# A change to a kernel

A Trainium2 kernel in raw Bass. Each change is traced through the code before it is run; then its result is given, and at the end why.

## The kernel

This version passes the check below. Parts that the changes do not touch are left out, as marked.

~~~python
from contextlib import ExitStack
import concourse.bass as bass
from concourse import mybir
P = 128
F32 = mybir.dt.float32
BF16 = mybir.dt.bfloat16
I32 = mybir.dt.int32
ALU = mybir.AluOpType
ACT = mybir.ActivationFunctionType
AX = mybir.AxisListType
EPS = 1e-5
D = 128
TILE = 128
TPC = 4
CHUNK = TILE * TPC
CPG = 4
TPG = TPC * CPG
GROUP = CHUNK * CPG
TNODES = 128
TNODES_BITS = 7
WIN = 80
TWIN = 24
WPB = 4
NK = P // TPC
SPAN = 1 << 13
def take(eng, sem, n=1):
    eng.wait_ge(sem, n)
    eng.sem_inc(sem, -n)
def flat(ap):
    return ap.rearrange("p a b -> p (a b)")
def over(ap, like, n):
    return ap.rearrange("p (o n) -> p o n", o=1).to_broadcast([P, like, n])
def each(ap, inner):
    p, n = ap.shape
    return ap.rearrange("p (n o) -> p n o", o=1).to_broadcast([p, n, inner])
def gnn_kernel(nc, x, src, dst, etype, norm, weight, w_comp, loop_w, h_bias,
               theta, phi, fc1, g0, b0, g1, b1, out):
    N = x.shape[0]
    E = src.shape[0]
    R, B = w_comp.shape
    NW = (N + TNODES - 1) // TNODES
    NXW = (N + WIN - 1) // WIN
    NTW = (N + TWIN - 1) // TWIN
    LASTN = N - (NW - 1) * TNODES
    NBU = (NW + WPB - 1) // WPB
    NWP = NBU * WPB
    NG = (E + GROUP - 1) // GROUP
    NCH = NG * CPG
    NB = (NG * TPG + P - 1) // P
    FULLB = E // (P * TILE)
    LROWS = E // TILE - FULLB * P
    LEDGE = E % TILE
    LASTC = E - (NCH - 1) * CHUNK
    ZW = B * TWIN
    EB = NB * TILE
    EVEN, ODD = NG - NG // 2, NG // 2
    assert NG % 2 == 1 and NBU % 2 == 1 and NW % 2 == 1
    assert 0 < LASTC <= CHUNK and FULLB == NB - 1 and LEDGE and NW > (NBU - 1) * WPB
    assert TPC * R == P and NW == NG
    ctx = ExitStack()
    def sb(name, shape, dt=F32):
        return ctx.enter_context(nc.sbuf_tensor(name, shape, dt))
    def sem(name):
        return ctx.enter_context(nc.semaphore(name))
    with ctx:
        atab = nc.dram_tensor("atab", [NWP * TNODES, 3 * D], BF16, kind="Internal").ap()
        btab = nc.dram_tensor("btab", [NWP * TNODES, D], F32, kind="Internal").ap()
        digits_d = nc.dram_tensor("digits_d", [2, NB * P * TILE], BF16, kind="Internal").ap()
        bounds_d = nc.dram_tensor("bounds_d", [NB, NK], I32, kind="Internal").ap()
        pairs_d = nc.dram_tensor("pairs_d", [NB, P // 2], I32, kind="Internal").ap()
        reaches_d = nc.dram_tensor("reaches_d", [NB, P], I32, kind="Internal").ap()
        wide_d = nc.dram_tensor("wide_d", [NB, P // TPG], I32, kind="Internal").ap()
        spill = nc.dram_tensor("spill", [NG, P, GROUP], F32, kind="Internal").ap()
        X = sb("X", [P, NWP, D])
        ACC = sb("ACC", [P, NWP * TNODES])
        iota_w = sb("iota_w", [P, TNODES])
        win_off0 = sb("win_off0", [P, NTW + 1])
        win_off = sb("win_off", [P, NXW + 1])
        node_col = sb("node_col", [P, NXW + 1])
        iota_h = sb("iota_h", [P, NW])
        ident = sb("ident", [P, P])
        identb = sb("identb", [P, P], BF16)
# ... lines 83 to 88 left out
        normT = sb("normT", [P, NB * P])
        hiT = sb("hiT", [P, NB * P])
        loT = sb("loT", [P, NB * P])
        bounds = sb("bounds", [1, NB * NK], I32)
        pairs = sb("pairs", [1, NB * P // 2], I32)
        reaches = sb("reaches", [1, NB * P], I32)
        wide = sb("wide", [1, NB * P // TPG], I32)
        ix = sb("ix", [P, 2, TPG], I32)
        G = sb("G", [P, 2, TPG, D])
        ohx = sb("ohx", [P, TPC, WIN])
        ohT = sb("ohT", [P, 2, CHUNK], BF16)
        ohTx = sb("ohTx", [P, CHUNK], BF16)
        oh_lo = sb("oh_lo", [P, 2, TPC, TNODES], BF16)
        oh_hi = sb("oh_hi", [P, 2, TPC, NW], BF16)
        small = sb("small", [P, 64])
        theta_s = sb("theta_s", [P, D])
        phi_s = sb("phi_s", [P, D])
        fc1_s = sb("fc1_s", [P, D])
        thph = sb("thph", [P, 2 * D])
        fc1T = sb("fc1T", [P, D])
        fc1sT = sb("fc1sT", [P, D])
        shift3 = sb("shift3", [96, TPC, D], BF16)
        diag = sb("diag", [P, D])
        diag_t = sb("diag_t", [P, D])
        loop_s = sb("loop_s", [P, D])
        bn_in = sb("bn_in", [P, 5])
        stats = sb("stats", [P, NCH, 6])
        ln_st = sb("ln_st", [P, NWP, 6])
        ln_mv = sb("ln_mv", [P, NWP, 2])
        ln_r = sb("ln_r", [P, NWP])
        rcnt = sb("rcnt", [P, NWP])
        xn = sb("xn", [P, 2, WPB * D])
        xT = sb("xT", [P, 2, WPB * D])
        bst = sb("bst", [P, 2, WPB * D])
        resid = sb("resid", [P, WPB * D])
        BIG_N = 15 * 1024
        BIG = sb("BIG", [P, BIG_N])
        at = [0]
        def part(n):
            at[0] += n
            assert at[0] <= BIG_N
            return BIG[:, at[0] - n:at[0]]
        stage = part(2 * GROUP).rearrange("p (s n) -> p s n", s=2)
        R2 = part(CPG * CHUNK).rearrange("p (s q d) -> p s q d", s=CPG, q=TPC)
        oh3 = part(GROUP)
        digits = oh3[0:2, :].bitcast(BF16).rearrange("p (s n) -> p s n", s=2)
        oh3 = oh3[:, 0:CPG * TPC * WIN].rearrange("p (s q n) -> p s q n", s=CPG, q=TPC)
        ast = part(WPB * 3 * D).bitcast(BF16).rearrange("p (s w a d) -> p s w a d", s=2, w=WPB, a=3)
        aw = part(CPG * 3 * D // 2).bitcast(BF16).rearrange("p (s a d) -> p s a d", s=CPG, a=3)
        dst_g = part(2 * TPG).rearrange("p (s t) -> p s t", s=2)
        awx = part(3 * D // 2).bitcast(BF16).rearrange("p (a d) -> p a d", a=3)
        hot = G[:, :, :, :].rearrange("p s t d -> p s (t d)")
        at[0] = 0
        coef = part(NB * P * B).rearrange("p (b t k) -> p b t k", b=NB, k=B)
        soh = part(CPG * TPC * ZW).rearrange("p (s q k n) -> p s q k n", s=CPG, q=TPC, k=B)
        zs = part(2 * TPC * ZW).rearrange("p (s q k n) -> p s q k n", s=2, q=TPC, k=B)
        sohx = part(ZW).rearrange("p (k n) -> p k n", k=B)
        zsx = part(ZW).rearrange("p (k n) -> p k n", k=B)
        gx = part(D)
        basis = part(B * D).rearrange("p (k f) -> p k f", k=B)
        rel_oh = part(NB * TILE).bitcast(BF16).rearrange("p (s n) -> p s n", s=2)
        typ_b = part(NB * TILE // 2).bitcast(BF16).rearrange("p (b e) -> p b e", b=NB)
        typ_s = flat(zs[:, :, :, :, :].rearrange("p s q k n -> p s (q k n)"))[:, 0:NB * TILE].bitcast(BF16)\
            .rearrange("p (s n) -> p s n", s=2)
        wbd = part(TPC * B)
        wbd_r = part(TPC * B)
        wbd_p = part(3 * TPC * B // 2).bitcast(BF16).rearrange("p (a n) -> p a n", a=3)
        sel = part(P).bitcast(BF16).rearrange("p (s n) -> p s n", s=2)
        p_int = part(2).bitcast(I32)
        xf, accf = flat(X[:, :, :]), ACC[:, :]
        def rows(of, k, dt=F32):
            v = of[:, EB * k:EB * (k + 1)]
            return (v if dt is F32 else v.bitcast(dt)).rearrange("p (b e) -> p b e", b=NB)
        r_src, r_typ, r_dst = (rows(xf, k, I32) for k in range(3))
        r_nrm, f_src, f_rel0, f_rel = (rows(xf, k) for k in range(3, 7))
        f_hi, f_lo, f_dst, f_min = (rows(accf, k) for k in range(4))
        a_hi, i_rel, i_hi = (rows(accf, k, I32) for k in range(4, 7))
        digs = flat(bst[:, :, :])
        dig_hi, dig_lo = (digs[:, k * EB // 2:(k + 1) * EB // 2].bitcast(BF16).rearrange("p (b e) -> p b e", b=NB)
                          for k in range(2))
        t_min, t_max, t_base, t_first = (part(NB) for _ in range(4))
        c_min, c_max = (part(NK)[0:NB, :] for _ in range(2))
        c_ext = part(2 * NK)[0:NB, :].bitcast(I32)
        c_win = part(NK)[0:NB, :].bitcast(I32)
        c_tile, e_min, e_ext = (xT[0:NB, 0, P * k:P * (k + 1)] for k in range(3))
        e_int = xn[0:NB, 0, 0:2 * P].bitcast(I32)
        e_reach = xn[0:NB, 0, 2 * P:3 * P].bitcast(I32)
        e_wide = xn[0:NB, 0, 3 * P:3 * P + P // TPG].bitcast(I32)
        e_pair = xn[0:NB, 1, 0:P // 2].bitcast(mybir.dt.int16)
        PS = ctx.enter_context(nc.psum_tensor("PS", [P, 8, 512], F32))
        const_done = sem("const_done")
        pads_set = sem("pads_set")
        x_in = sem("x_in")
        edges_in = {v: sem(f"{v}_rows_in") for v in ("src", "dst", "typ", "norm")}
        wcomp_in = sem("wcomp_in")
        wbd_zero = sem("wbd_zero")
        wts_in = sem("wts_in")
        dve_self = sem("dve_self")
        act_self = sem("act_self")
        pool_self = sem("pool_self")
        src_rows = sem("src_rows")
        rel0_rows = sem("rel0_rows")
        rel_rows = sem("rel_rows")
        hi_rows = sem("hi_rows")
        lo_rows = sem("lo_rows")
        typ_rows = sem("typ_rows")
        coef_consts = sem("coef_consts")
        sel_ready = sem("sel_ready")
        typ_s_ready = sem("typ_s_ready")
        typ_s_free = sem("typ_s_free")
        typ_ps = sem("typ_ps")
        rel_oh_ready = sem("rel_oh_ready")
        coef_ps = sem("coef_ps")
        coef_free = sem("coef_free")
        rows_used = sem("rows_used")
        acc_zero = sem("acc_zero")
        group_in = sem("group_in")
        setup_out = sem("setup_out")
        rows_out = sem("rows_out")
        minmax = sem("minmax")
        minmax_T = sem("minmax_T")
        base_rows = sem("base_rows")
        base_T = sem("base_T")
        bnd_in = sem("bnd_in")
        rows_T = sem("rows_T")
        cols_ready = sem("cols_ready")
        wT_ps = sem("wT_ps")
        wT_done = sem("wT_done")
        xwin_ready = sem("xwin_ready")
        xwT_ps = sem("xwT_ps")
        xwT_ready = sem("xwT_ready")
        loop_ps = sem("loop_ps")
        loop_done = sem("loop_done")
        z_ready = sem("z_ready")
        z_copied = sem("z_copied")
        zx_ready = sem("zx_ready")
        sums_done = sem("sums_done")
        zx_copied = sem("zx_copied")
        ix_ready = sem("ix_ready")
        ix_free = sem("ix_free")
        gathered = [sem(f"gathered{i}") for i in range(2 * CPG)]
        g_free = sem("g_free")
        oh_ready = sem("oh_ready")
        oh_free = sem("oh_free")
        seg_ready = sem("seg_ready")
        seg_free = sem("seg_free")
        ohx_ready = sem("ohx_ready")
        segx_ready = sem("segx_ready")
        added = sem("added")
        cnt_oh = sem("cnt_oh")
        cnt_done = sem("cnt_done")
        ticks = {e: sem(f"tick_{e}") for e in ("pe", "act", "sp", "pool", "dve")}
        accw_ready = sem("accw_ready")
        accw_ps = sem("accw_ps")
        sums_turned = sem("sums_turned")
        accw_used = sem("accw_used")
        var_ready = sem("var_ready")
        sd_ready = sem("sd_ready")
        xn_ready = sem("xn_ready")
        xn_kept = sem("xn_kept")
        xn_free = sem("xn_free")
        nT_ps = sem("nT_ps")
        nT_ready = sem("nT_ready")
        a_ps = sem("a_ps")
        b_ps = sem("b_ps")
        b_copied = sem("b_copied")
        a_split = sem("a_split")
        ast_ready = sem("ast_ready")
        bst_ready = sem("bst_ready")
        ast_out = [sem("ast_out0"), sem("ast_out1")]
        bst_out = [sem("bst_out0"), sem("bst_out1")]
        tabs_done = sem("tabs_done")
        dig_in = [sem("dig_in0"), sem("dig_in1")]
        dig_free = sem("dig_free")
        aw_in = [sem(f"aw_in{k}") for k in range(CPG)]
        aw_free = sem("aw_free")
# ... lines 265 to 294 left out
        def reached(eng, name, s, value):
            eng.wait_ge(s, value)
            eng.sem_inc(ticks[name], 1)
        def by_pairs(eng, n, body):
            body(0, 0, 0)
            body(1, 1, 0)
            with eng.Fori(1, n // 2) as i:
                body(2 * i, 0, i)
                body(2 * i + 1, 1, i)
            body(n - 1, 0, n // 2)
        def first_use(use):
            return isinstance(use, int) and use == 0
        def last(i, n):
            return isinstance(i, int) and i == n - 1
        def after(g, h, use, k):
            if k + 1 < CPG:
                return g, h, use, k + 1
            if last(g, NG):
                return None
            return g + 1, 1 - h, use + h, 0
        def reach_of(eng, c):
            return eng.value_load(bounds[0:1, bass.ds(c, 1)], min_val=SPAN, max_val=SPAN * (NXW + 1) - 1)
        def pair_of(eng, t):
            v = eng.value_load(pairs[0:1, bass.ds(t // 2, 1)], min_val=0, max_val=(N - 1) * ((1 << 16) + 1))
            return tuple(nc.s_assert_within(b, 0, N - 1, skip_runtime_bounds_check_because="it is a node")
                         for b in (v % (1 << 16), v // (1 << 16)))
        def tile_windows(eng, g, body, before):
            with eng.If(eng.value_load(wide[0:1, bass.ds(g, 1)], min_val=0, max_val=NTW) >= 1):
                before()
                with eng.Fori(0, TPG) as j:
                    reach = eng.value_load(reaches[0:1, bass.ds(TPG * g + j, 1)], min_val=SPAN, max_val=SPAN * (NTW + 1) - 1)
                    body(j, reach)
        def least_dst(eng, reach):
            return nc.s_assert_within(reach % SPAN, 0, N - 1, skip_runtime_bounds_check_because="it is a node")
        def further_windows(eng, reach, body):
            with eng.If(reach >= 2 * SPAN):
                with eng.Fori(1, reach // SPAN) as i:
                    body(i)
        def win(t, w):
            return t[:, bass.ds(w, 1), :].rearrange("p o d -> p (o d)")
        block = ctx.enter_context(nc.Block())
        @block.sync
        def _(sp):
# ... lines 338 to 364 left out
            sp.wait_ge(rows_used, 1)
            sp.dma_start(X[:, 0:NW - 1, :], x[0:(NW - 1) * TNODES, :].rearrange("(w p) d -> p w d", p=P)).then_inc(x_in, 16)
            sp.dma_start(X[0:LASTN, NW - 1, :], x[(NW - 1) * TNODES:N, :]).then_inc(x_in, 16)
            def store_tables(u, s, use):
                rows_u = bass.ds(u * (WPB * TNODES), WPB * TNODES)
                take(sp, bst_ready)
                sp.dma_start(btab[rows_u, :].rearrange("(w p) d -> p w d", p=P),
                             bst[:, s, :].rearrange("p (w d) -> p w d", w=WPB)).then_inc(bst_out[s], 16)
                take(sp, ast_ready)
                sp.dma_start(atab[rows_u, :].rearrange("(w p) n -> p w n", p=P),
                             ast[:, s, :, :, :].rearrange("p w a d -> p w (a d)")).then_inc(ast_out[s], 16)
# ... lines 376 to 380 left out
            def load_digits(g, h):
                take(sp, dig_free)
                sp.dma_start(digits[:, h, :], digits_d[:, bass.ds(g * GROUP, GROUP)]).then_inc(dig_in[h], 16)
# ... lines 384 to 391 left out
                    def further(i):
                        take(sp, awx_free)
                        at_w = nc.s_assert_within(base + i * WIN, 0, N - 1, skip_runtime_bounds_check_because="no window starts past the greatest dst")
                        sp.dma_start(awx[0:WIN].rearrange("p a d -> p (a d)"), atab[bass.ds(at_w, WIN), :]).then_inc(awx_in, 16)
# ... lines 396 to 400 left out
            def load_e(g, h, use):
                take(sp, st_free)
                sp.dma_start(stage[:, h, :], spill[bass.ds(g, 1), :, :].rearrange("o p n -> (o p) n")).then_inc(st_in[h], 16)
# ... lines 404 to 407 left out
            def store_out(u, s, use):
                take(sp, res_ready)
                r = xn[:, s, :].rearrange("p (w d) -> p w d", w=WPB)
                if last(u, NBU):
                    full = NW - 1 - WPB * u
                    if full:
                        sp.dma_start(out[u * WPB * TNODES:(NW - 1) * TNODES, :].rearrange("(w p) d -> p w d", p=P),
                                     r[:, 0:full, :]).then_inc(res_out[s], 16)
                    sp.dma_start(out[(NW - 1) * TNODES:N, :], r[0:LASTN, full, :]).then_inc(res_out[s], 16)
                    sp.wait_ge(res_out[s], 16 * (use + 1 + (full > 0)))
                else:
                    sp.dma_start(out[bass.ds(u * (WPB * TNODES), WPB * TNODES), :].rearrange("(w p) d -> p w d", p=P), r)\
                      .then_inc(res_out[s], 16)
            by_pairs(sp, NBU, store_out)
            sp.wait_ge(res_out[1], 16 * (NBU // 2))
        @block.gpsimd
        def _(pool):
# ... lines 425 to 432 left out
            nc.gpsimd.affine_select(out=ident[:, :], in_=ident[:, :], compare_op=ALU.not_equal, fill=1.0, base=0,
                                    pattern=[[-1, P]], channel_multiplier=1).then_inc(const_done, 1)
            for t, step, n, cm in ((iota_w, 1, TNODES, 0), (win_off, WIN, NXW + 1, 0), (win_off0, TWIN, NTW + 1, 0), (node_col, WIN, NXW + 1, 1), (iota_h, 1, NW, 0)):
                nc.gpsimd.iota(t[:, :], pattern=[[step, n]], base=0, channel_multiplier=cm,
                               allow_small_or_imprecise_dtypes=True).then_inc(const_done, 1)
# ... lines 438 to 454 left out
            def zero_sums():
                pool.wait_ge(rows_used, 1)
                nc.gpsimd.memset(ACC[:, :], 0.0).then_inc(acc_zero, 1)
            gathers(x, zero_sums)
            def keep(u, s, use):
                take(pool, xn_kept)
                nc.gpsimd.tensor_copy(flat(X[:, bass.ds(u * WPB, WPB), :]), xn[:, s, :]).then_inc(xn_free, 1)
# ... lines 462 to 466 left out
            def one_hots(g, h, use):
                nc.gpsimd.tensor_copy(dst_g[:, h, :], dstT[:, bass.ds(TPG * g, TPG)]).then_inc(pool_self, 1)
                take(pool, pool_self)
                for k in range(CPG):
                    take(pool, oh_free)
                    for q in range(TPC):
                        t = TPC * k + q
                        ins = nc.gpsimd.tensor_scalar(oh3[:, k, q, :], iota_w[:, 0:WIN], dst_g[:, h, t:t + 1], None, ALU.is_equal)
                    ins.then_inc(oh_ready, 1)
            by_pairs(pool, NG, one_hots)
        @block.tensor
        def _(pe):
            pe.wait_ge(const_done, 9)
            arrays = iter(range(6))
            def to_columns(f):
                k = next(arrays)
                if k >= 3:
                    pe.wait_ge(cols_ready, k - 2)
                for b in range(NB):
                    mm = pe.transpose(PS[:, 2 + 2 * (k % 3) + b // 4, (b % 4) * P:(b % 4 + 1) * P], f[:, b, :], ident[:, :])
                mm.then_inc(rows_T, 1)
# ... lines 488 to 508 left out
            def spread_types(s):
                take(pe, sel_ready)
                pe.matmul(PS[:, 2 * s, :], sel[:, s, :], typ_b[:, 0:4, :], start=True, stop=True)
                pe.matmul(PS[:, 2 * s + 1, 0:(NB - 4) * TILE], sel[:, s, :], typ_b[:, 4:NB, :], start=True, stop=True).then_inc(typ_ps, 1)
            def look_up_coef(s):
                take(pe, coef_free)
                take(pe, rel_oh_ready)
                for b in range(NB):
                    for a in range(3):
                        mm = pe.matmul(PS[:, 4 + s, b * TPC * B:(b + 1) * TPC * B], rel_oh[:, s, b * TILE:(b + 1) * TILE],
                                       wbd_p[:, a, :], start=(a == 0), stop=(a == 2), skip_group_check=True)
                mm.then_inc(coef_ps, 1)
# ... lines 521 to 531 left out
            def scaled_sums(g, h, use, k):
                reached(pe, "pe", gathered[CPG * h + k], 16 * TPC * (use + 1))
                if k == CPG - 1:
                    pe.sem_inc(ix_free, 1)
                take(pe, oh_ready)
                for q in range(TPC):
                    mm = pe.matmul(PS[:, 2 * (k % 2) + q // 2, (q % 2) * ZW:(q % 2 + 1) * ZW], G[:, h, TPC * k + q, :],
                                   soh[:, k, q, :, :].rearrange("p k n -> p (k n)"), start=True, stop=True)
                mm.then_inc(z_ready, 1)
            def add_messages(g, h, use):
                def whole_group():
                    for k in range(CPG):
                        reached(pe, "pe", gathered[CPG * h + k], 16 * TPC * (use + 1))
                    pe.sem_inc(group_in, 1)
                def tile(j, reach):
                    def further(i):
                        take(pe, ohx_ready)
                        pe.matmul(PS[:, 6, 0:ZW], gx, sohx.rearrange("p k n -> p (k n)"), start=True, stop=True).then_inc(zx_ready, 1)
                        take(pe, zx_copied)
                        for b in range(B):
                            mm = pe.matmul(PS[:, 6, ZW:ZW + TWIN], basis[:, b, :], zsx[:, b, :], start=(b == 0), stop=(b == B - 1))
                        mm.then_inc(segx_ready, 1)
                    further_windows(pe, reach, further)
                tile_windows(pe, g, tile, whole_group)
                for k in range(CPG):
# ... lines 557 to 561 left out
                    for b in range(B):
                        mm = pe.matmul(PS[:, 4 + k % 2, 0:TPC * TWIN], basis[:, b, :], zs[:, k % 2, :, b, :],
                                       start=(b == 0), stop=(b == B - 1))
                    mm.then_inc(seg_ready, 1)
# ... lines 566 to 574 left out
            def turn_sums(u, s, use):
                take(pe, accw_ready)
                take(pe, accw_used)
                for w in range(WPB):
                    mm = pe.transpose(PS[:, s, w * D:(w + 1) * D], xT[:, s, w * D:(w + 1) * D], ident[:, :])
                mm.then_inc(sums_turned, 1)
            by_pairs(pe, NBU, turn_sums)
            def node_tables(u, s, use):
                take(pe, xn_ready)
                for w in range(WPB):
                    mm = pe.transpose(PS[:, 2 + s, w * D:(w + 1) * D], xn[:, s, w * D:(w + 1) * D], ident[:, :])
                mm.then_inc(nT_ps, 1)
                take(pe, nT_ready)
                for half, bank, free, full in ((0, 4 + s, a_split, a_ps), (1, 6 + s, b_copied, b_ps)):
                    take(pe, free)
                    for w in range(WPB):
                        mm = pe.matmul(PS[:, bank, w * D:(w + 1) * D], xT[:, s, w * D:(w + 1) * D],
                                       thph[:, half * D:(half + 1) * D], start=(w == 0), stop=(w == WPB - 1), skip_group_check=True)
                    mm.then_inc(full, 1)
            by_pairs(pe, NBU, node_tables)
            def spread_dst(g, h, use, k):
                if k == 0:
                    reached(pe, "pe", dig_in[h], 16 * (use + 1))
                take(pe, d_free)
                pe.matmul(PS[:, k % 2, :], onesb[0:2, :], digits[:, h, k * CHUNK:(k + 1) * CHUNK],
                          start=True, stop=True).then_inc(d_ready, 1)
            def edge_features(g, h, use):
                for k in range(CPG):
# ... lines 603 to 618 left out
                    for q in range(TPC):
                        mm = pe.matmul(PS[:, 7, 0:NW], oh_lo[:, k % 2, q, :], oh_hi[:, k % 2, q, :],
                                       start=(isinstance(g, int) and g == 0 and k == 0 and q == 0),
                                       stop=(last(g, NG) and k == CPG - 1 and q == TPC - 1), skip_group_check=True)
                    mm.then_inc(cnt_done, 1)
                    def further(i):
                        take(pe, awx_in, 16)
                        take(pe, ohTx_ready)
                        for a in range(3):
                            mm = pe.matmul(PS[:, 2 + k % 2, :], awx[0:WIN, a, :], ohTx[0:WIN, :],
                                           start=False, stop=(a == 2), skip_group_check=True)
                        mm.then_inc(lookx_done, 1)
# ... lines 631 to 633 left out
            def second_product(g, h, use):
                take(pe, hot_ready)
                pe.sem_inc(st_free, 1)
                for k in range(CPG):
                    take(pe, e2_free)
                    pe.matmul(PS[:, CPG * h + k, :], fc1T[:, :], hot[:, h, k * CHUNK:(k + 1) * CHUNK],
                              start=True, stop=True).then_inc(e2_ready, 1)
# ... lines 641 to 645 left out
            def second_again(g, h, use, k):
                take(pe, hot_ready)
                if k == CPG - 1:
                    pe.sem_inc(st_free, 1)
                pe.matmul(PS[:, k, :], onesb[0:96, :], shift3[:, :, :].rearrange("p q d -> p (q d)"),
                          start=True, stop=False, skip_group_check=True)
                for q in range(TPC):
                    t = TPC * k + q
                    mm = pe.matmul(PS[:, k, q * D:(q + 1) * D], hot[:, h, t * TILE:(t + 1) * TILE], fc1sT[:, :],
                                   start=False, stop=(q == TPC - 1), skip_group_check=True)
                mm.then_inc(y_ready, 1)
# ... lines 657 to 670 left out
                    def further(i):
                        take(pe, ohx_ready)
                        for q in range(TPC):
                            mm = pe.matmul(PS[:, 6, 0:WIN], R2[:, k, q, :], ohx[:, q, :],
                                           start=(q == 0), stop=(q == TPC - 1))
                        mm.then_inc(segx_ready, 1)
# ... lines 677 to 683 left out
        def _(act):
# ... lines 685 to 687 left out
            def columns(k, to):
                act.wait_ge(rows_T, k + 1)
                at_b = 2 + 2 * (k % 3)
                act.activation(to[:, :], flat(PS[:, at_b:at_b + 2, :])[:, 0:NB * P], ACT.Copy).then_inc(cols_ready, 1)
# ... lines 692 to 697 left out
            act.activation(typ_b, r_typ, ACT.Copy).then_inc(typ_rows, 1)
            for k, to in enumerate((dst0T, normT, dstT, hiT, loT)):
                columns(k + 1, to)
            def select_tiles(c, s):
                act.activation(sel[:, s, :].rearrange("p (q r) -> p q r", r=R), each(identb[:, bass.ds(c * TPC, TPC)], R),
                               ACT.Copy).then_inc(sel_ready, 1)
            act.wait_ge(coef_consts, 1)
            for c in range(2):
                select_tiles(c, c)
            def copy_types(s):
                take(act, typ_ps)
                take(act, typ_s_free)
                act.activation(typ_s[:, s, :], flat(PS[:, 2 * s:2 * s + 2, :])[:, 0:NB * TILE], ACT.Copy).then_inc(typ_s_ready, 1)
# ... lines 711 to 731 left out
            def turned_sums(bias):
                def copy_sums(u, s, use):
                    if not first_use(use):
                        take(act, accw_ps)
                    act.activation(xT[:, s, :], ACC[:, bass.ds(u * (WPB * TNODES), WPB * TNODES)], ACT.Identity,
                                   bias=bias).then_inc(accw_ready, 1)
                by_pairs(act, NBU, copy_sums)
                take(act, accw_ps, 2)
# ... lines 740 to 744 left out
            def copy_b(u, s, use):
                take(act, nT_ps)
                act.activation(xT[:, s, :], PS[:, 2 + s, :], ACT.Copy).then_inc(nT_ready, 1)
                take(act, b_ps)
                if not first_use(use):
                    reached(act, "act", bst_out[s], 16 * use)
                act.activation(bst[:, s, :], PS[:, 6 + s, :], ACT.Copy).then_inc(act_self, 1)
                take(act, act_self)
                act.sem_inc(bst_ready, 1)
                act.sem_inc(b_copied, 1)
# ... lines 755 to 785 left out
            def deviation(at):
                take(act, bn_var)
                act.activation(small[:, at + 3:at + 4], small[:, at + 2:at + 3], ACT.Sqrt).then_inc(bn_sd, 1)
            deviation(0)
            act.wait_ge(bn0_ready, 1)
            def relu_e(g, h, use):
                reached(act, "act", st_in[h], 16 * (use + 1))
                take(act, hot_free)
                act.activation(hot[:, h, :], stage[:, h, :], ACT.Relu, bias=small[:, 6:7],
                               scale=small[:, 5:6]).then_inc(hot_ready, 1)
# ... lines 796 to 798 left out
            def relu_e_again(g, h, use, k):
                if k == 0:
                    reached(act, "act", st_in[h], 16 * (use + 1 + (EVEN, ODD)[h]))
                c = slice(k * CHUNK, (k + 1) * CHUNK)
                act.activation(hot[:, h, c], stage[:, h, c], ACT.Relu, bias=small[:, 6:7],
                               scale=small[:, 5:6]).then_inc(hot_ready, 1)
            def relu_e2(g, h, use):
                for k in range(CPG):
                    if not last(g, NG):
                        relu_e_again(g + 1, 1 - h, use + h, k)
                    take(act, y_ready)
                    take(act, r2_free)
                    act.activation(R2[:, k, :, :].rearrange("p q d -> p (q d)"), PS[:, k, :],
                                   ACT.Relu).then_inc(r2_ready, 1)
            for k in range(CPG):
                relu_e_again(0, 0, 0, k)
            by_pairs(act, NG, relu_e2)
            turned_sums(0.0)
            take(act, var_ready)
            act.activation(ln_r[:, :], ln_mv[:, :, 1], ACT.Sqrt).then_inc(sd_ready, 1)
        @block.vector
        def _(dve):
            def step(ins):
                ins.then_inc(dve_self, 1)
                take(dve, dve_self)
            dve.wait_ge(const_done, 9)
            step(dve.tensor_copy(p_int[:, 0:1], node_col[:, 0:1]))
            step(dve.tensor_scalar(p_int[:, 1:2], p_int[:, 0:1], R.bit_length() - 1, None, ALU.arith_shift_right))
            step(dve.scalar_tensor_tensor(out=rel_col[:, :], in0=p_int[:, 1:2], scalar=-float(R), in1=p_int[:, 0:1],
                                          op0=ALU.mult, op1=ALU.add))
            step(dve.tensor_copy(identb[:, :], ident[:, :]))
            dve.wait_ge(edges_in["dst"], 48)
            step(dve.tensor_copy(f_dst, r_dst))
            step(dve.tensor_scalar(f_min, f_dst, 0.0, float(1 << 13), ALU.is_lt, ALU.mult))
            step(dve.tensor_tensor(f_min, f_min, f_dst, ALU.add))
            step(dve.tensor_reduce(t_min, f_min, AX.X, ALU.min))
            step(dve.tensor_reduce(t_max, f_dst, AX.X, ALU.max))
            dve.sem_inc(minmax, 1)
            step(dve.tensor_scalar(t_first, t_min, float(N - 1), None, ALU.min))
            step(dve.tensor_tensor(f_rel0, f_dst, each(t_first, TILE), ALU.subtract))
            dve.sem_inc(rel0_rows, 1)
            take(dve, minmax_T)
            dve.tensor_reduce(c_max, PS[0:NB, 0, P:2 * P].rearrange("b (c t) -> b c t", t=TPC), AX.X, ALU.max)
            step(dve.tensor_reduce(c_min, PS[0:NB, 0, 0:P].rearrange("b (c t) -> b c t", t=TPC), AX.X, ALU.min))
            step(dve.tensor_copy(c_tile.rearrange("b (c t) -> b c t", t=TPC), each(c_min, TPC)))
            dve.sem_inc(base_rows, 1)
            step(dve.tensor_tensor(c_max, c_max, c_min, ALU.subtract))
            step(dve.tensor_copy(c_ext[:, 0:NK], c_max))
            assert WIN == 16 * 5 and N <= 16 * 1023
            step(dve.tensor_scalar(c_ext[:, NK:2 * NK], c_ext[:, 0:NK], 4, None, ALU.arith_shift_right))
            step(dve.tensor_scalar(c_ext[:, 0:NK], c_ext[:, NK:2 * NK], 205.0, None, ALU.mult))
            step(dve.tensor_scalar(c_ext[:, NK:2 * NK], c_ext[:, 0:NK], 10, None, ALU.arith_shift_right))
            step(dve.tensor_scalar(c_min, c_min, float(SPAN), None, ALU.add))
            step(dve.scalar_tensor_tensor(out=c_win, in0=c_ext[:, NK:2 * NK], scalar=float(SPAN), in1=c_min,
                                          op0=ALU.mult, op1=ALU.add))
            dve.sem_inc(setup_out, 1)
            take(dve, base_T)
            step(dve.tensor_copy(t_base, PS[:, 1, 0:NB]))
            step(dve.tensor_tensor(f_rel, f_dst, each(t_base, TILE), ALU.subtract))
            dve.sem_inc(rel_rows, 1)
            assert TWIN == 8 * 3 and N <= 8 * 1023
            step(dve.tensor_scalar(e_min, PS[0:NB, 0, 0:P], float(N - 1), None, ALU.min))
            step(dve.tensor_tensor(e_ext, PS[0:NB, 0, P:2 * P], e_min, ALU.subtract))
            step(dve.tensor_scalar(e_int[:, 0:P], e_ext, 0.0, None, ALU.max))
            step(dve.tensor_scalar(e_int[:, P:2 * P], e_int[:, 0:P], 3, None, ALU.arith_shift_right))
            step(dve.tensor_scalar(e_int[:, 0:P], e_int[:, P:2 * P], 683.0, None, ALU.mult))
            step(dve.tensor_scalar(e_int[:, P:2 * P], e_int[:, 0:P], 11, None, ALU.arith_shift_right))
            step(dve.tensor_copy(e_ext, e_int[:, P:2 * P]))
            step(dve.tensor_reduce(e_wide, e_ext.rearrange("b (g t) -> b g t", t=TPG), AX.X, ALU.max))
            step(dve.tensor_copy(e_pair, e_min))
            step(dve.tensor_scalar(e_min, e_min, float(SPAN), None, ALU.add))
            step(dve.scalar_tensor_tensor(out=e_reach, in0=e_ext, scalar=float(SPAN), in1=e_min, op0=ALU.mult, op1=ALU.add))
            dve.sem_inc(setup_out, 1)
            step(dve.tensor_copy(i_rel, f_rel))
            step(dve.tensor_scalar(i_hi, i_rel, TNODES_BITS, None, ALU.arith_shift_right))
            dve.tensor_scalar(dig_hi, i_hi, float(TNODES), None, ALU.mult)
            step(dve.scalar_tensor_tensor(out=dig_lo, in0=i_hi, scalar=-float(TNODES), in1=i_rel, op0=ALU.mult, op1=ALU.add))
            dve.sem_inc(setup_out, 1)
            step(dve.tensor_scalar(a_hi, r_dst, TNODES_BITS, None, ALU.arith_shift_right))
            step(dve.tensor_copy(f_hi, a_hi))
            dve.sem_inc(hi_rows, 1)
            step(dve.scalar_tensor_tensor(out=f_lo, in0=f_hi, scalar=-float(TNODES), in1=f_dst, op0=ALU.mult, op1=ALU.add))
            dve.sem_inc(lo_rows, 1)
            dve.wait_ge(wcomp_in, 16 * TPC)
            for a in range(3):
                step(dve.tensor_copy(wbd_p[:, a, :], wbd if a == 0 else wbd_r))
                if a < 2:
                    step(dve.tensor_tensor(wbd_r, wbd if a == 0 else wbd_r, wbd_p[:, a, :], ALU.subtract))
            dve.sem_inc(coef_consts, 1)
            dve.wait_ge(wT_ps, 1)
            step(dve.tensor_copy(thph[:, 0:D], PS[:, 6, 0:D]))
            step(dve.tensor_copy(fc1T[:, :], PS[:, 6, 2 * D:3 * D]))
            step(dve.tensor_tensor(thph[:, D:2 * D], PS[:, 6, D:2 * D], thph[:, 0:D], ALU.subtract))
            dve.wait_ge(cols_ready, 6)
            dve.wait_ge(typ_rows, 1)
            step(dve.memset(X[:, NW - 1:NWP, :], 0.0))
            dve.sem_inc(rows_used, 1)
            dve.sem_inc(wT_done, 1)
            dve.sem_inc(coef_free, 2)
            dve.sem_inc(typ_s_free, 2)
            def one_hot_types(s):
                take(dve, typ_s_ready)
                dve.tensor_scalar(rel_oh[:, s, :], typ_s[:, s, :], rel_col[:, :], None, ALU.is_equal).then_inc(rel_oh_ready, 1)
            def scale_coef(c, s):
                tiles = bass.ds(c * TPC, TPC)
                nrm = normT[:, :].rearrange("p (b t o) -> p b t o", b=NB, o=1)[:, :, tiles, :].to_broadcast([P, NB, TPC, B])
                take(dve, coef_ps)
                dve.sem_inc(typ_s_free, 1)
                dve.tensor_tensor(coef[:, :, tiles, :],
                                  PS[:, 4 + s, 0:NB * TPC * B].rearrange("p (b q k) -> p b q k", b=NB, q=TPC),
                                  nrm, ALU.mult).then_inc(coef_free, 1)
            one_hot_types(0)
            with dve.Fori(0, NK // 2 - 1) as i:
                one_hot_types(1)
                scale_coef(2 * i, 0)
                one_hot_types(0)
                scale_coef(2 * i + 1, 1)
            one_hot_types(1)
            scale_coef(NK - 2, 0)
            scale_coef(NK - 1, 1)
            dve.drain().then_inc(dve_self, 1)
            take(dve, dve_self)
            dve.wait_ge(bnd_in, 64)
            def add_sums(g, k, bank):
                reach = reach_of(dve, CPG * g + k)
                base = least_dst(dve, reach)
                acc = ACC[:, bass.ds(base, WIN)]
                take(dve, added)
                dve.sem_inc(seg_free, 1)
                take(dve, seg_ready)
                dve.tensor_tensor(acc, acc, PS[:, bank + k % 2, 0:WIN], ALU.add).then_inc(added, 1)
                def further(i):
                    for q in range(TPC):
                        t = TPG * g + TPC * k + q
                        step(dve.tensor_scalar(ohx[:, q, :], iota_w[:, 0:WIN], win_off[:, bass.ds(i, 1)],
                                               dstT[:, bass.ds(t, 1)], ALU.add, ALU.is_equal))
                    dve.sem_inc(ohx_ready, 1)
                    take(dve, segx_ready)
                    accx = ACC[:, bass.ds(nc.s_assert_within(base + i * WIN, 0, N - 1, skip_runtime_bounds_check_because="no window starts past the greatest dst"), WIN)]
                    take(dve, added)
                    dve.tensor_tensor(accx, accx, PS[:, bank + 2, 0:WIN], ALU.add).then_inc(added, 1)
                further_windows(dve, reach, further)
            coefs = coef.rearrange("p b t k -> p (b t k)")
            def scaled_hot(g, k, q):
                t = TPG * g + TPC * k + q
                ins = dve.scalar_tensor_tensor(out=soh[:, k, q, :, :], in0=over(iota_w[:, 0:TWIN], B, TWIN),
                                               scalar=dst0T[:, bass.ds(t, 1)], in1=each(coefs[:, bass.ds(t * B, B)], TWIN),
                                               op0=ALU.is_equal, op1=ALU.mult)
                if q == TPC - 1:
                    ins.then_inc(oh_ready, 1)
            def add_messages(g, h, use):
                def tile(j, reach):
                    t = TPG * g + j
                    take(dve, added)
                    step(dve.tensor_copy(gx, G[:, h, bass.ds(j, 1), :].rearrange("p o d -> p (o d)")))
                    def further(i):
                        step(dve.tensor_scalar(ohx[:, 0, 0:TWIN], iota_w[:, 0:TWIN], win_off0[:, bass.ds(i, 1)],
                                               dst0T[:, bass.ds(t, 1)], ALU.add, ALU.is_equal))
                        step(dve.tensor_tensor(sohx, over(ohx[:, 0, 0:TWIN], B, TWIN), each(coefs[:, bass.ds(t * B, B)], TWIN), ALU.mult))
                        dve.sem_inc(ohx_ready, 1)
                        take(dve, zx_ready)
                        step(dve.tensor_copy(zsx.rearrange("p k n -> p (k n)"), PS[:, 6, 0:ZW]))
                        dve.sem_inc(zx_copied, 1)
                        take(dve, segx_ready)
                        accx = ACC[:, bass.ds(nc.s_assert_within(reach % SPAN + i * TWIN, 0, N - 1, skip_runtime_bounds_check_because="no window starts past the greatest dst"), TWIN)]
                        step(dve.tensor_tensor(accx, accx, PS[:, 6, ZW:ZW + TWIN], ALU.add))
                    further_windows(dve, reach, further)
                    dve.sem_inc(added, 1)
                tile_windows(dve, g, tile, lambda: take(dve, group_in))
                for k in range(CPG):
                    firsts = pair_of(dve, TPG * g + TPC * k)
                    take(dve, added)
                    dve.sem_inc(seg_free, 1)
                    if k == 0:
                        dve.sem_inc(loop_done, 1)
                    firsts += pair_of(dve, TPG * g + TPC * k + 2)
                    accs = [ACC[:, bass.ds(b, TWIN)] for b in firsts]
                    nxt = after(g, h, use, k)
                    nxt = nxt and after(*nxt)
                    nxt = nxt and after(*nxt)
                    take(dve, seg_ready)
                    dve.sem_inc(g_free, 1)
                    for q in range(TPC):
                        if q > 0:
                            take(dve, added)
                        dve.tensor_tensor(accs[q], accs[q], PS[:, 4 + k % 2, q * TWIN:(q + 1) * TWIN], ALU.add).then_inc(added, 1)
                        if nxt:
                            scaled_hot(nxt[0], nxt[3], q)
                acc = ACC[:, bass.ds(g * TNODES, TNODES)]
                take(dve, loop_ps)
                take(dve, added)
                dve.tensor_tensor(acc, acc, PS[:, 7, P:2 * P], ALU.add).then_inc(added, 1)
            dve.sem_inc(seg_free, 1)
            take(dve, acc_zero)
            dve.sem_inc(added, 1)
            for k in range(3):
                for q in range(TPC):
                    scaled_hot(0, k, q)
            by_pairs(dve, NG, add_messages)
            take(dve, added)
            take(dve, seg_free)
            dve.sem_inc(sums_done, 1)
            def moments(u):
                for w in range(WPB):
                    dve.bn_stats(win(ln_st, u * WPB + w), win(X, u * WPB + w))
            def layer_norm_stats():
                dve.drain()
                m0, m1, v0, v1 = ln_st[:, :, 1], ln_st[:, :, 4], ln_st[:, :, 2], ln_st[:, :, 5]
                step(dve.tensor_tensor(ln_mv[:, :, 0], m0, m1, ALU.add))
                step(dve.tensor_scalar(ln_mv[:, :, 0], ln_mv[:, :, 0], 0.5, None, ALU.mult))
                step(dve.tensor_tensor(ln_mv[:, :, 1], m0, m1, ALU.subtract))
                step(dve.tensor_scalar(ln_mv[:, :, 1], ln_mv[:, :, 1], 0.5, None, ALU.mult))
                step(dve.tensor_tensor(ln_mv[:, :, 1], ln_mv[:, :, 1], ln_mv[:, :, 1], ALU.mult))
                step(dve.tensor_tensor(ln_r[:, :], v0, v1, ALU.add))
                step(dve.scalar_tensor_tensor(out=ln_mv[:, :, 1], in0=ln_r[:, :], scalar=1.0 / D, in1=ln_mv[:, :, 1],
                                              op0=ALU.mult, op1=ALU.add))
                step(dve.tensor_scalar(ln_mv[:, :, 1], ln_mv[:, :, 1], EPS, None, ALU.add))
                dve.sem_inc(var_ready, 1)
                take(dve, sd_ready)
                step(dve.reciprocal(ln_r[:, :], ln_r[:, :]))
            def normalise(u, s):
                for w in range(WPB):
                    v = u * WPB + w
                    ins = dve.tensor_scalar(xn[:, s, w * D:(w + 1) * D], win(X, v), ln_mv[:, bass.ds(v, 1), 0],
                                            ln_r[:, bass.ds(v, 1)], ALU.subtract, ALU.mult)
                return ins
            dve.sem_inc(accw_used, 2)
            def residual0(u, s, use):
                take(dve, sums_turned)
                dve.sem_inc(accw_ps, 1)
                xb = flat(X[:, bass.ds(u * WPB, WPB), :])
                step(dve.scalar_tensor_tensor(out=xb, in0=PS[:, s, :], scalar=0.0, in1=xb, op0=ALU.max, op1=ALU.add))
                dve.sem_inc(accw_used, 1)
                moments(u)
            by_pairs(dve, NBU, residual0)
            layer_norm_stats()
            dve.sem_inc(a_split, 2)
            dve.sem_inc(xn_free, 2)
            def send_normal(u, s, use):
                take(dve, xn_free)
                step(normalise(u, s))
                dve.sem_inc(xn_kept, 1)
                dve.sem_inc(xn_ready, 1)
            def split_a(u, s, use):
                if not last(u, NBU):
                    send_normal(u + 1, 1 - s, use + s)
                take(dve, a_ps)
                if not first_use(use):
                    reached(dve, "dve", ast_out[s], 16 * use)
                ps = PS[:, 4 + s, :].rearrange("p (w d) -> p w d", w=WPB)
                res = resid[:, :].rearrange("p (w d) -> p w d", w=WPB)
                hi, mid, low = (ast[:, s, :, a, :] for a in range(3))
                step(dve.tensor_copy(hi, ps))
                step(dve.tensor_tensor(res, ps, hi, ALU.subtract))
                dve.sem_inc(a_split, 1)
                step(dve.tensor_copy(mid, res))
                step(dve.tensor_tensor(low, res, mid, ALU.subtract))
                dve.sem_inc(ast_ready, 1)
            send_normal(0, 0, 0)
            by_pairs(dve, NBU, split_a)
            take(dve, xn_free, 2)
            def count_hots(g, k):
                tiles = bass.ds(TPG * g + TPC * k, TPC)
                take(dve, cnt_done)
                dve.tensor_tensor(oh_lo[:, k % 2, :, :], over(iota_w[:, :], TPC, TNODES), each(loT[:, tiles], TNODES), ALU.is_equal)
                dve.tensor_tensor(oh_hi[:, k % 2, :, :], over(iota_h[:, :], TPC, NW), each(hiT[:, tiles], NW),
                                  ALU.is_equal).then_inc(cnt_oh, 1)
            dve.sem_inc(cnt_done, 2)
            dve.sem_inc(dig_free, 2)
            dve.sem_inc(d_free, 2)
            dve.sem_inc(aw_free, CPG)
            dve.sem_inc(awx_free, 1)
            def look_up(k):
                take(dve, d_ready)
                dve.tensor_scalar(ohT[0:WIN, k % 2, :], PS[0:WIN, k % 2, :], node_col[0:WIN, 0:1], None, ALU.is_equal).then_inc(ohT_ready, 1)
            def first_moments(g, h, k):
                c = CPG * g + k
                take(dve, e_copied)
                cols = LASTC if last(c, NCH) else CHUNK
                dve.bn_stats(win(stats, c), stage[:, h, k * CHUNK:k * CHUNK + cols])
            def edge_features(g, h, use):
                for k in range(CPG):
                    nxt = after(g, h, use, k)
                    if nxt:
                        look_up(nxt[3])
                        count_hots(nxt[0], nxt[3])
                    reach = reach_of(dve, CPG * g + k)
                    take(dve, look_done)
                    def further(i):
                        dve.tensor_scalar(ohTx[0:WIN, :], PS[0:WIN, k % 2, :], node_col[0:WIN, bass.ds(i, 1)], None,
                                          ALU.is_equal).then_inc(ohTx_ready, 1)
                        take(dve, lookx_done)
                        dve.sem_inc(awx_free, 1)
                    further_windows(dve, reach, further)
                    for s in (d_free, g_free, aw_free, e_ready):
                        dve.sem_inc(s, 1)
                    if k == CPG - 1:
                        dve.sem_inc(dig_free, 1)
                        dve.sem_inc(ix_free, 1)
                    if k >= 1:
                        first_moments(g, h, k - 1)
                first_moments(g, h, CPG - 1)
                dve.drain().then_inc(e_measured, 1)
            look_up(0)
            count_hots(0, 0)
            by_pairs(dve, NG, edge_features)
            take(dve, cnt_done, 2)
            step(dve.memset(rcnt[:, :], 1.0))
            step(dve.tensor_scalar(rcnt[:, 0:NW], PS[:, 7, 0:NW], 1.0, None, ALU.max))
            step(dve.reciprocal(rcnt[:, :], rcnt[:, :]))
            def scale_and_shift(at, g, b):
                dve.drain()
                step(dve.bn_aggr(small[:, at + 1:at + 3], flat(stats[:, :, :])))
                step(dve.tensor_scalar(small[:, at + 2:at + 3], small[:, at + 2:at + 3], EPS, None, ALU.add))
                dve.sem_inc(bn_var, 1)
                take(dve, bn_sd)
                step(dve.reciprocal(small[:, at + 4:at + 5], small[:, at + 3:at + 4]))
                step(dve.tensor_tensor(small[:, at + 5:at + 6], small[:, at + 4:at + 5], bn_in[:, g:g + 1], ALU.mult))
                step(dve.tensor_tensor(small[:, at + 7:at + 8], small[:, at + 1:at + 2], small[:, at + 5:at + 6], ALU.mult))
                step(dve.tensor_tensor(small[:, at + 6:at + 7], bn_in[:, b:b + 1], small[:, at + 7:at + 8], ALU.subtract))
            dve.memset(shift3[:, :, :], 0.0)
            scale_and_shift(0, 0, 1)
            dve.sem_inc(e2_free, 2 * CPG)
            dve.sem_inc(bn0_ready, 1)
            def second_moments(g, h, use):
                for k in range(CPG):
                    c = CPG * g + k
                    take(dve, e2_ready)
                    cols = LASTC if last(c, NCH) else CHUNK
                    dve.bn_stats(win(stats, c), PS[:, CPG * h + k, 0:cols]).then_inc(e2_free, 1)
                dve.sem_inc(hot_free, 1)
            by_pairs(dve, NG, second_moments)
            dve.wait_ge(e2_free, 2 * CPG)
            scale_and_shift(8, 2, 3)
            step(dve.tensor_scalar(diag[:, :], fc1_s[:, :], small[:, 13:14], None, ALU.mult))
            step(dve.tensor_scalar(diag_t[:, :], ident[:, :], small[:, 14:15], None, ALU.mult))
            dve.sem_inc(fc1_scaled, 1)
            take(dve, acc_zero)
            take(dve, fc1s_ps)
            step(dve.tensor_copy(fc1sT[:, :], PS[:, 0, 0:D]))
            shift_all, rest = resid[:, 0:D], resid[:, D:2 * D]
            part_all = oh_lo[:, 0, 0, :]
            step(dve.tensor_copy(shift_all, PS[:, 1, 0:D]))
            for a in range(3):
                step(dve.tensor_copy(part_all, shift_all))
                row = slice(32 * a, 32 * a + 1)
                step(dve.tensor_copy(shift3[row, :, :], part_all[row, :].rearrange("p (o d) -> p o d", o=1).to_broadcast([1, TPC, D])))
                if a < 2:
                    step(dve.tensor_tensor(rest, shift_all, part_all, ALU.subtract))
                    step(dve.tensor_copy(shift_all, rest))
            dve.sem_inc(r2_free, CPG)
            dve.sem_inc(oh_free, CPG)
            dve.sem_inc(pass3_go, 1)
            def sum_edges(g, h, use):
                for k in range(CPG):
                    add_sums(g, k, 4)
                    dve.sem_inc(r2_free, 1)
                    dve.sem_inc(oh_free, 1)
# ... lines 1157 to 1160 left out
            def residual1(u, s, use):
                take(dve, sums_turned)
                dve.sem_inc(accw_ps, 1)
                for w in range(WPB):
                    v = u * WPB + w
                    ins = dve.scalar_tensor_tensor(out=resid[:, w * D:(w + 1) * D], in0=PS[:, s, w * D:(w + 1) * D],
                                                   scalar=rcnt[:, bass.ds(v, 1)], in1=win(X, v), op0=ALU.mult, op1=ALU.add)
                step(ins)
                dve.sem_inc(accw_used, 1)
                xb = flat(X[:, bass.ds(u * WPB, WPB), :])
                step(dve.scalar_tensor_tensor(out=xb, in0=resid[:, :], scalar=0.0, in1=xb, op0=ALU.max, op1=ALU.add))
                moments(u)
            by_pairs(dve, NBU, residual1)
            layer_norm_stats()
            def result(u, s, use):
                if not first_use(use):
                    reached(dve, "dve", res_out[s], 16 * use)
                normalise(u, s).then_inc(res_ready, 1)
            by_pairs(dve, NBU, result)
_INS = ['x', 'src', 'dst', 'edge_type_32', 'edge_weight1', 'L0_gnn_weight', 'L0_gnn_w_comp', 'L0_gnn_loop_weight',
        'L0_gnn_h_bias', 'L1_gnn_theta_w', 'L1_gnn_phi_w', 'L1_gnn_fc1_w', 'L1_gnn_bn0_g', 'L1_gnn_bn0_b',
        'L1_gnn_bn1_g', 'L1_gnn_bn1_b']
def kernel(**inputs):
# ... lines 1184 to 1188 left out
    for name in _INS:
        a = np.ascontiguousarray(inputs[name])
        arrays[f"in_{name}"] = a
        args.append(nc.dram_tensor(f"in_{name}", a.shape, mybir.dt.from_np(a.dtype), kind="ExternalInput").ap())
    out = nc.dram_tensor("out_0", inputs["x"].shape, F32, kind="ExternalOutput").ap()
# ... lines 1194 to 1196 left out
~~~

## The check

Each version is built for the chip and then run in the instruction-level simulator with its race detector on. The run must end, and the outputs must be finite and agree with the reference within bounds. A version can fail by a data race, a semaphore race, a deadlock, NaN or inf, wrong values, a read of memory that it has not written, or a refusal by the build. The simulator fills memory that was never written with NaN and refuses most reads of bytes that still belong to an earlier tile.

## Change 1, to the kernel above

~~~diff
--- before.py
+++ after.py
@@ -176,6 +176,8 @@
         e_wide = xn[0:NB, 0, 3 * P:3 * P + P // TPG].bitcast(I32)
         e_pair = xn[0:NB, 1, 0:P // 2].bitcast(mybir.dt.int16)
         PS = ctx.enter_context(nc.psum_tensor("PS", [P, 8, 512], F32))
+        steps0 = PS[:, 7, 2 * P:2 * P + TWIN]
+        steps_lo, steps_hi = PS[:, 5, 0:TNODES], PS[:, 5, TNODES:TNODES + NW]
         const_done = sem("const_done")
         pads_set = sem("pads_set")
         x_in = sem("x_in")
@@ -894,6 +896,7 @@
             step(dve.memset(X[:, NW - 1:NWP, :], 0.0))
             dve.sem_inc(rows_used, 1)
             dve.sem_inc(wT_done, 1)
+            step(dve.tensor_copy(steps0, iota_w[:, 0:TWIN]))
             dve.sem_inc(coef_free, 2)
             dve.sem_inc(typ_s_free, 2)
             def one_hot_types(s):
@@ -941,7 +944,7 @@
             coefs = coef.rearrange("p b t k -> p (b t k)")
             def scaled_hot(g, k, q):
                 t = TPG * g + TPC * k + q
-                ins = dve.scalar_tensor_tensor(out=soh[:, k, q, :, :], in0=over(iota_w[:, 0:TWIN], B, TWIN),
+                ins = dve.scalar_tensor_tensor(out=soh[:, k, q, :, :], in0=over(steps0, B, TWIN),
                                                scalar=dst0T[:, bass.ds(t, 1)], in1=each(coefs[:, bass.ds(t * B, B)], TWIN),
                                                op0=ALU.is_equal, op1=ALU.mult)
                 if q == TPC - 1:
@@ -1057,11 +1060,13 @@
             send_normal(0, 0, 0)
             by_pairs(dve, NBU, split_a)
             take(dve, xn_free, 2)
+            step(dve.tensor_copy(steps_lo, iota_w[:, :]))
+            step(dve.tensor_copy(steps_hi, iota_h[:, :]))
             def count_hots(g, k):
                 tiles = bass.ds(TPG * g + TPC * k, TPC)
                 take(dve, cnt_done)
-                dve.tensor_tensor(oh_lo[:, k % 2, :, :], over(iota_w[:, :], TPC, TNODES), each(loT[:, tiles], TNODES), ALU.is_equal)
-                dve.tensor_tensor(oh_hi[:, k % 2, :, :], over(iota_h[:, :], TPC, NW), each(hiT[:, tiles], NW),
+                dve.tensor_tensor(oh_lo[:, k % 2, :, :], over(steps_lo, TPC, TNODES), each(loT[:, tiles], TNODES), ALU.is_equal)
+                dve.tensor_tensor(oh_hi[:, k % 2, :, :], over(steps_hi, TPC, NW), each(hiT[:, tiles], NW),
                                   ALU.is_equal).then_inc(cnt_oh, 1)
             dve.sem_inc(cnt_done, 2)
             dve.sem_inc(dig_free, 2)
~~~

### Trace

1. The hunks in order.
- Hunk 1 names three views of `PS`: `steps0` is bank 7, columns 256 to 279; `steps_lo` is bank 5, columns 0 to 127; `steps_hi` is bank 5, columns 128 to 128+NW-1.
- Hunk 2 adds a DVE copy of `iota_w` into `steps0`, after the `rows_used` and `wT_done` increments.
- Hunk 3 makes `scaled_hot` read `steps0` as in0.
- Hunk 4 adds DVE copies into `steps_lo` and `steps_hi` after `take(dve, xn_free, 2)`, and `count_hots` reads those. No semaphore changes.

2. Are the views legal? Each is fp32 on 128 partitions. `steps0` ends at column 280 of 512. `steps_hi` needs NW <= 384, but TPC*R == P gives only R, and N is not printed. PE writes `PS[:, 7, 0:NW]` and the loop result uses `P:2 * P`. `win_off` and `iota_h` sizes do not fix NW. The assert `N <= 8 * 1023` bounds NW by 64, so `steps_hi` ends by column 192. This closes.

3. Are the operands legal? The Trainium skill's PSUM page lets VectorE write 4-byte dtypes and read one PSUM tensor per instruction. In `scaled_hot` only in0 is PSUM; `dst0T` and `coefs` are SBUF. In `count_hots` `loT` and `hiT` are SBUF. Closed.

4. Are `steps0` bytes initialised before being read? The copy is wrapped in `step`, so it completes before `scaled_hot(0, 0, 0)`. Column transposes with k=2 and k=5 use banks 6 and 7, and could reach columns 256 to 279. `dve.wait_ge(cols_ready, 6)` means all six have been evacuated. The weight results in bank 6 are behind `wT_ps`. The type pass uses banks 0 to 3 and the coefficient pass banks 4 and 5. No printed later write of the message pass names those columns; a matmul's start flag clears bits, not data. The values survive.

5. Bank 5 in hunk 4. Last use there: `split_a` with s=1 at u=NBU-2, and its `take(dve, a_ps)` orders PE's write before the DVE reads, which are stepped. The final u has s=0 and uses bank 4. So the copies meet no earlier PE write. During the edge pass the printed PE writes go to banks `k % 2`, `2 + k % 2` and 7. Lines 603 to 618 are left out, so another target there is not judged. The second product reaches bank 5 only after `e2_free`, incremented after the last `count_hots` and `take(dve, cnt_done, 2)`. Nothing printed conflicts.

6. Bank 7 in the message pass: who else is in it while `scaled_hot` reads? DVE ends each group with
`take(dve, loop_ps)` and then adds `PS[:, 7, P:2 * P]`. So PE writes bank 7 once per group. PE's permission is `if k == 0: dve.sem_inc(loop_done, 1)`, which follows `take(dve, added)`, the completion of the previous group's add out of bank 7. Before the change DVE had no other access to bank 7 until `loop_ps`.

7. Trip g=1, k=0. DVE takes `added`, increments `loop_done`, takes `seg_ready`, then for q=0 to 3 issues the add and `scaled_hot(nxt[0], nxt[3], q)`, where nxt is g=1, k=3. Each reads bank 7, columns 256 to 279, on all 128 partitions. Trips k=1, 2, 3 do the same for group 2, k=0, 1, 2: 16 reads before `take(dve, loop_ps)`. The exact place of PE's loop product, in lines left out, is not known.

8. Could some placement be ordered? `loop_done` precedes the reads, and `loop_ps` is taken after all of them. The reads carry an increment of their own only at q=3, `oh_ready`, for sums three chunks ahead. If PE writes just after its k=0 segment product, the reads of k=0 run beside it. If it writes after its k=3 segment product, `seg_ready` releases DVE's k=3 reads at that very time. No printed wait holds DVE's reads back until that write ends. In the last group `nxt` is None for k=1 to 3, but the earlier groups suffice.

9. Do disjoint columns help? The PSUM page says that TensorE writing and VectorE reading one bank × quadrant at once is `PSUM_COLLISION`, even at disjoint columns. Both cover all four quadrants. The care is needed per bank, and this one is missing.

10. Hunk 2's copy also comes after `dve.sem_inc(wT_done, 1)`, so it may meet PE work released by that; those PE lines are left out, so this stays only possible.

11. Values, formats and counts hold: no deadlock, NaN or refusal follows. The fault ranked first is the bank 7 overlap of `scaled_hot` reads with PE's loop product; the hunk 2 write is a lesser possibility. The forecast is a PSUM bank conflict, reported as a data race.

Verdict before the run: it fails with a data race (chance of passing: 17 in 100).

### Result

The version failed with a data race.

~~~text
PsumBankConflict: PSUM bank conflict (core 0): PE WRITE(PS) and the earlier DVE READ(PS) both use PSUM bank 7, partitions 0-31, and nothing orders them: the earlier instruction is DVE instruction #131 and engine PE is only synchronized with DVE instructions through #127.
Prior Instruction I-6669 : DVE TensorScalarPtr out=[dt.float32@BIG_set+9664:[[15360, 128], [1, 192]]] in=[dt.float32@PS_set+3840:[[4096, 128], [0, 8], [1, 24]], dt.float32@dst0T_set+13:[[896, 128], [1, 1]], dt.float32@BIG_set+104:[[15360, 128], [1, 8], [0, 24]]] op0=AluOpType.is_equal reverse0=False op1=AluOpType.mult reverse1=False apply_transpose=False is_tensor_scalar_addr=False is_scalar_tensor_tensor=True is_tensor_tensor_scan=False negate_second_output=False 
Current Instruction I-2335 :  PE Matmult out=[dt.float32@PS_set+3584:[[4096, 128], [1, 128]]] in=[dt.float32@ident_set:[[128, 128], [1, 128]], dt.float32@xn_set:[[1024, 128], [1, 128]]] start_tensor_calc=True stop_tensor_calc=True is_transpose=True tile_size=(128, 128) tile_position=(0, 0)  update:S[xwT_ps]++1
~~~

## Trying a fix

Steps 6 to 8 found it. DVE #131 is `scaled_hot(0, 3, 1)`, reading `PS` at 3840 = 7·512+256. PE, synchronized through #127, writes 3584, bank 7: the `xwT_ps` transpose. The repair needs an ordered bank; bank 6 has `ohx_ready`, `zx_ready` and `segx_ready`.

~~~diff
--- before.py
+++ after.py
@@ -177,5 +177,5 @@
         e_pair = xn[0:NB, 1, 0:P // 2].bitcast(mybir.dt.int16)
         PS = ctx.enter_context(nc.psum_tensor("PS", [P, 8, 512], F32))
-        steps0 = PS[:, 7, 2 * P:2 * P + TWIN]
+        steps0 = PS[:, 6, 2 * P:2 * P + TWIN]
         steps_lo, steps_hi = PS[:, 5, 0:TNODES], PS[:, 5, TNODES:TNODES + NW]
         const_done = sem("const_done")
@@ -895,7 +895,7 @@
             dve.wait_ge(typ_rows, 1)
             step(dve.memset(X[:, NW - 1:NWP, :], 0.0))
+            step(dve.tensor_copy(steps0, iota_w[:, 0:TWIN]))
             dve.sem_inc(rows_used, 1)
             dve.sem_inc(wT_done, 1)
-            step(dve.tensor_copy(steps0, iota_w[:, 0:TWIN]))
             dve.sem_inc(coef_free, 2)
             dve.sem_inc(typ_s_free, 2)
~~~

In bank 6 the printed message-pass PE writes lie in `further`, behind `ohx_ready`, and end at column 216, below 256. DVE waits for `zx_ready` and `segx_ready` before further reads. The copy now precedes `wT_done`, after the weight and column results are read. Counts stay equal. Risks are a left-out PE use of bank 6 during setup or messages, and of bank 5 in the edge pass. A pass is likelier than not. Chance of passing: 77 in 100.

The patched version passed the check.

The pass confirms that `steps0` can stand in bank 6; the patched version was not run on a chip. The PE lines of the setup and the message pass that are left out could not be read against bank 6, so for them the choice rests on the run alone. The patch cures the fault and keeps every PSUM operand of the change. Moving the copy ahead of `rows_used` and `wT_done` makes their waiters wait for it too; no run tested that move alone, so its need is not proven. "Steps 6 to 8 found it" holds for the unordered reads, but those steps expected the loop product, not the transpose. No other printed place needs mending.

## Why change 1 failed

The checker's message names the rule by bank and partitions: two engines that use one PSUM bank on the same partitions need an ordering. The columns do not matter, since here PE writes columns 0 to 127 and DVE reads columns 256 to 279. In the passing kernel `scaled_hot` read `iota_w` in SBUF, so in each group DVE touched bank 7 only after `take(dve, loop_ps)`.

A chip is harmed too: the Trainium skill's PSUM page says that a TensorE write against a VectorE read in one bank × quadrant at the same time raises `PSUM_COLLISION`, even at disjoint columns, with wrong data read.

The trace in hindsight. Steps 6 to 9 decided it: the `scaled_hot` reads of bank 7 lie between `loop_done` and `loop_ps`. Step 6 is false in "So PE writes bank 7 once per group": besides the loop product, read by DVE at columns 128 to 255, PE transposes a window of `xn` into columns 0 to 127. Step 11's "PE's loop product" is therefore not the reported partner; that pair likely conflicts too, but no run shows it. The lines that issue these two PE writes and their waits are left out, so step 6's claim about PE's permission was inference. The message confirms step 9 on disjoint columns. Step 10's possibility was not reported; the patched version both changes the copy's bank and moves it before `wT_done`. The bank 5 accesses of step 5 passed in the patched version.

To carry over. When a constant operand of VectorE is moved from SBUF into spare columns of a PSUM bank, list every TensorE write and every ScalarE read or write in that bank, on the 32-partition quadrants that VectorE uses, that could run beside the copy or the reads. Find the wait that orders each one, since free columns give no protection.
